# A change to a kernel

A Trainium2 kernel in Tile. Each change is traced through the code before it is run; then its result is given, and at the end why.

## The inputs

From the reference program:

~~~python
kernel_name = 'mk_sandwich_d2_jaxref_r8_d8c273'
~~~

The reference program's inputs, by name, type and shape:

~~~text
L0_attn_x: float32 [4, 1024, 128]
L0_attn_time_decay: float32 [128]
L0_attn_time_first: float32 [128]
L0_attn_time_shift: float32 [1, 1, 128]
L0_attn_Wk: float32 [128, 128]
L0_attn_Wv: float32 [128, 128]
L0_attn_Wr: float32 [128, 128]
L0_attn_Wck: float32 [512, 128]
L0_attn_Wcv: float32 [128, 512]
L0_attn_Wcr: float32 [128, 128]
L0_attn_ln1_w: float32 [128]
L0_attn_ln1_b: float32 [128]
L0_attn_ln2_w: float32 [128]
L0_attn_ln2_b: float32 [128]
L0_ffn_w_gate: float32 [16, 128]
L0_ffn_w1_e: float32 [16, 64, 128]
L0_ffn_w3_e: float32 [16, 64, 128]
L0_ffn_w2_e: float32 [16, 128, 64]
L0_ffn_w1_s: float32 [128, 128]
L0_ffn_w3_s: float32 [128, 128]
L0_ffn_w2_s: float32 [128, 128]
L1_attn_Wq: float32 [128, 128]
L1_attn_Wk: float32 [128, 128]
L1_attn_Wv: float32 [128, 128]
L1_attn_Wbeta: float32 [128, 32]
L1_attn_bbeta: float32 [32]
L1_attn_Wo: float32 [128, 128]
L1_attn_bo: float32 [128]
L1_attn_ln_gamma: float32 [128]
L1_attn_ln_beta: float32 [128]
L1_ffn_attn_norm_w: float32 [128]
L1_ffn_ffn_norm_w: float32 [128]
L1_ffn_wq: float32 [128, 128]
L1_ffn_wk: float32 [32, 128]
L1_ffn_wv: float32 [32, 128]
L1_ffn_wo: float32 [128, 128]
L1_ffn_gate_w: float32 [8, 128]
L1_ffn_expert_w: float32 [8, 128, 128]
~~~

## The kernel

This version passes the check below. Parts that the changes do not touch are left out, as marked.

~~~python
from collections import deque
from contextlib import ExitStack
import numpy as np
import concourse.bass as bass
import concourse.tile as tile
from concourse import mybir
from concourse.masks import make_causal_mask, make_identity
from concourse._compat import with_exitstack
FP = mybir.dt.float32
BF = mybir.dt.bfloat16
AF = mybir.ActivationFunctionType
ALU = mybir.AluOpType
AX = mybir.AxisListType
PSUM = bass.MemoryType.PSUM
P = 128
NB = 4
T = 1024
CH = 512
NH = T // CH
NBLK = T // P
MASKED = -1.0e30
VECS = [
    "time_first", "time_shift", "ln1_w", "ln1_b", "ln2_w", "ln2_b", "bo", "ln_gamma",
    "ln_beta", "attn_norm_w", "ffn_norm_w", "bbeta0", "bbeta1",
]
VI = {n: i for i, n in enumerate(VECS)}
def r3(ap, a):
    return ap.rearrange("p (a b) -> p a b", a=a)
@with_exitstack
def sandwich(ctx: ExitStack, tc: tile.TileContext, x, vecs, cmats, rope, wa, wb, wc, wd, out):
    nc = tc.nc
    const = ctx.enter_context(tc.tile_pool(name="const", bufs=1))
    dram = ctx.enter_context(tc.tile_pool(name="dram", bufs=2, space=bass.MemoryType.DRAM))
    for_a, for_b = ExitStack(), ExitStack()
    pa = for_a.enter_context(tc.tile_pool(name="pa", bufs=1, side="left"))
    pb = for_b.enter_context(tc.tile_pool(name="pb", bufs=1, side="right"))
    nc.scalar.preload_act_table_set("natural_log_exp_and_others")
    cm = const.tile([P, 3 * P + 64], FP, name="cm")
    nc.sync.dma_start(out=cm, in_=cmats)
    center, mean, selden = (cm[:, i * P : (i + 1) * P] for i in range(3))
    into = r3(cm[:, 3 * P :], 2)
    vt = const.tile([P, len(VECS)], FP, name="vt")
    nc.sync.dma_start(out=vt, in_=vecs)
    def vec(name):
        i = VI[name]
        return vt[:, i : i + 1]
    xT = [const.tile([P, T], FP, name=f"xT{b}") for b in range(NB)]
    means = const.tile([P, NB, NBLK], FP, name="means")
    xtok = {}
    def load_x(b, h):
        xt = pa.tile([P, 4, P], FP, tag="xtok", name="xtok", bufs=2)
        nc.sync.dma_start(out=xt, in_=x[b, h * CH : (h + 1) * CH, :].rearrange("(n p) c -> p n c", p=P))
        xtok[b, h] = xt
    load_x(0, 0)
    wat = pa.tile([P, 12, P], FP, name="wat", bufs=1)
    nc.sync.dma_start(out=wat, in_=wa.rearrange("p (a b) -> p a b", a=12))
    load_x(0, 1)
    wbt = pb.tile([P, 3 * 1024 + 3 * 128 + 16], FP, name="wbt")
    nc.sync.dma_start(out=wbt, in_=wb)
    wct = const.tile([P, 4 * P + 32], FP, name="wct", bufs=1)
    nc.sync.dma_start(out=wct, in_=wc)
    ident = const.tile([P, P], FP, name="ident")
    make_identity(nc, ident)
    def filled(val, name):
        t = const.tile([P, 1], FP, name=name)
        nc.gpsimd.memset(t, val)
        return t
    one = filled(1.0, "one")
    eps5 = filled(1e-5, "eps5")
    eps6 = filled(1e-6, "eps6")
    eps10 = filled(1e-10, "eps10")
    eps11 = filled(1e-11, "eps11")
    class Room:
        def __init__(self, pool, stage, bufs, sbuf=None, own=""):
            self.pool, self.stage, self.bufs, self.sbuf, self.own = pool, stage, bufs, sbuf, own
        def __call__(self, shape, name, dt=FP):
            return self.pool.tile(shape, dt, tag="mm" + self.stage, name=name, bufs=self.bufs)
        def scratch(self, tag, shape=(P, CH), bufs=2):
            return self.sbuf.tile(list(shape), FP, tag=tag + self.own, name=tag, bufs=bufs)
    def chunk(h):
        return slice(h * CH, (h + 1) * CH)
    def rstd(var, eps, scale=1.0, to=None):
        r = var if to is None else to
        nc.scalar.activation(r, var, AF.Ln, bias=eps, scale=scale)
        nc.scalar.activation(r, r, AF.Exp, scale=-0.5)
        return r
    def mean_square(pp, src, bias=0.0):
        sq = pp.scratch("rs")
        nc.scalar.activation(sq, src, AF.Square, bias=bias)
        return project(pp, mean, sq, "ln_v")
    def sigmoid(dst, src, plus=0.0):
        nc.vector.tensor_scalar(dst, src, plus, -41.0, ALU.add, ALU.max)
        nc.scalar.activation(dst, dst, AF.Exp, scale=-1.0)
        nc.scalar.activation(dst, dst, AF.Ln, bias=one)
        nc.scalar.activation(dst, dst, AF.Exp, scale=-1.0)
    def project(pp, lhsT, rhs, name):
        ps = pp([P, CH], name)
        nc.tensor.matmul(ps, lhsT=lhsT, rhs=rhs, start=True, stop=True)
        return ps
    def topk(vals, nb, n_e, k, restart, pool):
        v8 = pool.tile([P, nb, 8], FP, name="v8")
        for n in range(nb):
            nc.vector.max(out=v8[:, n, :], in_=vals[:, n, :])
        shape = [P, nb, n_e]
        thr = v8[:, :, k - 1 : k].to_broadcast(shape)
        sel = pool.tile(shape, FP, name="sel")
        nc.vector.tensor_tensor(sel, vals, thr, op=ALU.is_gt)
        eq = pool.tile(shape, FP, name="eq")
        nc.vector.tensor_tensor(eq, vals, thr, op=ALU.is_equal)
        left = pool.tile([P, nb, 1], FP, name="left")
        nc.vector.tensor_reduce(left, sel, AX.X, ALU.add)
        nc.vector.tensor_scalar(left, left, -1.0, float(k), ALU.mult, ALU.add)
        nth = pool.tile(shape, FP, name="nth")
        flat = "p n e -> p (n e)"
        nc.vector.tensor_tensor_scan(
            nth.rearrange(flat), restart.rearrange(flat), eq.rearrange(flat), 0.0,
            op0=ALU.mult, op1=ALU.add,
        )
        nc.vector.tensor_tensor(nth, nth, left.to_broadcast(shape), op=ALU.is_le)
        nc.vector.tensor_mul(eq, eq, nth)
        nc.vector.tensor_add(sel, sel, eq)
        return sel
    def restarts(nb, n_e, pool, name):
        t = pool.tile([P, nb, n_e], FP, name=name, bufs=1)
        nc.gpsimd.memset(t, 1.0)
        nc.gpsimd.memset(t[:, :, 0:1], 0.0)
        return t
    def normalized(w, nb, n_e, plus, pool):
        s = pool.tile([P, nb, 1], FP, name="wsum")
        nc.vector.tensor_reduce(s, w, AX.X, ALU.add)
        if plus:
            nc.vector.tensor_scalar_add(s, s, plus)
        nc.vector.reciprocal(s, s)
        nc.vector.tensor_mul(w, w, s.to_broadcast([P, nb, n_e]))
    nfirst = const.tile([P, 1], FP, name="nfirst")
    nc.gpsimd.tensor_scalar_mul(nfirst, vec("time_first"), -1.0)
    def stage_a(b, pp):
        own = pp.own
        ts = vec("time_shift")
        def buf(tag, shape=(P, CH), bufs=1):
            return pa.tile(list(shape), FP, tag=tag + own, name=tag, bufs=bufs)
        x1 = buf("x1", (P, T))
        h2 = buf("h2", (P, T + 1))
        carry = buf("carry", (P, 4), 2)
        nc.gpsimd.tensor_copy(carry[:, 0:1], ts)
        nc.gpsimd.memset(carry[:, 1:2], 0.0)
        nc.gpsimd.memset(carry[:, 2:3], 1.0)
        nc.gpsimd.memset(carry[:, 3:4], 0.0)
        def chained(tag, which):
            t = buf(tag, (P, CH + 1))
            nc.gpsimd.tensor_copy(t[:, 0:1], carry[:, which : which + 1])
            return t
        def keep(t, which, h):
            if h + 1 < NH:
                nc.gpsimd.tensor_copy(carry[:, which : which + 1], t[:, CH : CH + 1])
        def sigmoid_steps(dst, src, plus=0.0):
            nc.vector.tensor_scalar(dst, src, plus, -41.0, ALU.add, ALU.max)
            yield
            nc.scalar.activation(dst, dst, AF.Exp, scale=-1.0)
            nc.scalar.activation(dst, dst, AF.Ln, bias=one)
            nc.scalar.activation(dst, dst, AF.Exp, scale=-1.0)
            yield
        for h in range(NH):
            c = chunk(h)
            if (b, h) not in xtok:
                load_x(b, h)
            xt = xtok[b, h]
            at = means[:, b, h * 4 : h * 4 + 4]
            nc.vector.tensor_reduce(at, xt, AX.X, ALU.add)
            nc.vector.tensor_scalar_mul(at, at, 1.0 / P)
            nc.gpsimd.tensor_sub(xt, xt, at.unsqueeze(2).to_broadcast([P, 4, P]))
            yield
            pt = pp([P, CH], "x_t")
            for j in range(4):
                nc.tensor.transpose(pt[:, j * P : (j + 1) * P], xt[:, j, :], ident)
            nc.scalar.copy(xT[b][:, c], pt)
            yield
            var = mean_square(pp, xT[b][:, c])
            yield
            rs = rstd(var, eps5, to=pp.scratch("rs"))
            both = rstd(var, eps10, scale=1.0 + 1e-5)
            yield
            nc.gpsimd.tensor_mul(x1[:, c], xT[b][:, c], rs)
            hs = chained("hs", 0)
            nc.vector.scalar_tensor_tensor(
                hs[:, 1:], xT[b][:, c], vec("ln1_w"), both, op0=ALU.mult, op1=ALU.mult
            )
            nc.vector.tensor_scalar_add(hs[:, 1:], hs[:, 1:], vec("ln1_b"))
            keep(hs, 0, h)
            yield
            xxx = buf("xxx")
            nc.gpsimd.tensor_sub(xxx, hs[:, 1:], hs[:, :CH])
            nc.vector.scalar_tensor_tensor(xxx, xxx, ts, hs[:, 1:], op0=ALU.mult, op1=ALU.add)
            yield
            k, v, r = buf("k"), buf("v"), buf("r")
            nc.scalar.copy(k, project(pp, wat[:, 0, :], xxx, "k_ps"))
            nc.vector.tensor_copy(v, project(pp, wat[:, 1, :], xxx, "v_ps"))
            yield
            later_r = sigmoid_steps(r, project(pp, wat[:, 2, :], xxx, "r_ps"))
            mx = chained("mx", 1)
            nc.vector.tensor_tensor_scan(mx[:, 1:], k, k, mx[:, 0:1], op0=ALU.max, op1=ALU.max)
            keep(mx, 1, h)
            yield
            next(later_r)
            d = buf("d")
            nc.gpsimd.tensor_sub(d, mx[:, :CH], mx[:, 1:])
            nc.scalar.activation(d, d, AF.Exp)
            ss = chained("ss", 2)
            nc.gpsimd.tensor_sub(ss[:, 1:], k, mx[:, 1:])
            nc.scalar.activation(ss[:, 1:], ss[:, 1:], AF.Exp)
            yield
            nc.vector.tensor_tensor_scan(ss[:, 1:], d, ss[:, 1:], ss[:, 0:1], op0=ALU.mult, op1=ALU.add)
            keep(ss, 2, h)
            yield from later_r
            nc.scalar.activation(d, ss[:, :CH], AF.Ln)
            yield
            nc.vector.tensor_add(d, d, mx[:, :CH])
            nc.vector.tensor_sub(d, d, k)
            yield
            e1, e2 = mx[:, :CH], k
            nc.vector.tensor_scalar_min(e1, d, 0.0)
            nc.scalar.activation(e1, e1, AF.Exp)
            nc.vector.tensor_scalar_max(e2, d, 0.0)
            nc.scalar.activation(e2, e2, AF.Exp, scale=-1.0)
            yield
            nc.vector.tensor_mul(e2, e2, v)
            aa = chained("aa", 3)
            nc.vector.tensor_tensor_scan(aa[:, 1:], e1, e2, aa[:, 0:1], op0=ALU.mult, op1=ALU.add)
            keep(aa, 3, h)
            yield
            yield from sigmoid_steps(d, d, nfirst)
            o = xxx
            nc.gpsimd.tensor_sub(o, aa[:, :CH], v)
            nc.vector.tensor_mul(o, o, d)
            yield
            nc.gpsimd.tensor_add(o, o, v)
            nc.vector.tensor_mul(o, o, r)
            yield
            nc.gpsimd.tensor_add(x1[:, c], x1[:, c], o)
            yield
            pc_ = project(pp, center, x1[:, c], "ln_c")
            var = mean_square(pp, pc_)
            yield
            rs = rstd(var, eps5, to=pp.scratch("rs"))
            yield
            now = h2[:, 1 + h * CH : 1 + (h + 1) * CH]
            nc.vector.scalar_tensor_tensor(now, pc_, vec("ln2_w"), rs, op0=ALU.mult, op1=ALU.mult)
            nc.vector.tensor_scalar_add(now, now, vec("ln2_b"))
            yield
        nc.gpsimd.tensor_copy(h2[:, 0:1], h2[:, T : T + 1])
        for h in range(NH):
            c = chunk(h)
            now = h2[:, 1 + h * CH : 1 + (h + 1) * CH]
            xx2 = buf("xxx")
            nc.gpsimd.tensor_sub(xx2, h2[:, c], now)
            nc.vector.scalar_tensor_tensor(xx2, xx2, ts, now, op0=ALU.mult, op1=ALU.add)
            yield
            rc = buf("r")
            later_r = sigmoid_steps(rc, project(pp, wat[:, 11, :], xx2, "rc_ps"))
            next(later_r)
            kcs = []
            for j in range(4):
                kc = pa.tile([P, CH], FP, tag="kc", name="kc", bufs=4)
                nc.scalar.activation(kc, project(pp, wat[:, 3 + j, :], xx2, "kc_ps"), AF.Relu)
                nc.scalar.activation(kc, kc, AF.Square)
                kcs.append(kc)
            pv = pp([P, CH], "vv_ps")
            for j in range(4):
                nc.tensor.matmul(pv, lhsT=wat[:, 7 + j, :], rhs=kcs[j], start=(j == 0), stop=(j == 3))
            yield
            yield from later_r
            nc.vector.tensor_mul(rc, pv, rc)
            nc.gpsimd.tensor_add(rc, rc, x1[:, c])
            yield
            pc_ = project(pp, center, rc, "ln_c")
            var = mean_square(pp, pc_)
            yield
            rs = rstd(var, eps5, to=pp.scratch("rs"))
            yield
            nc.vector.tensor_mul(rc, pc_, rs)
            nc.gpsimd.tensor_add(xT[b][:, c], xT[b][:, c], rc)
            yield
    tri = pb.tile([P, 4, 4], FP, name="tri")
# ... lines 284 to 292 left out
    def centered(w3d, n, pool, name):
        m = pool.tile([P, n, 1], FP, name=name, bufs=1)
        nc.vector.tensor_reduce(m, w3d, AX.X, ALU.add)
        nc.vector.tensor_scalar_mul(m, m, 1.0 / P)
        nc.gpsimd.tensor_sub(w3d, w3d, m.to_broadcast([P, n, P]))
    centered(w2, 8, pb, "w2mean")
    centered(w2s.unsqueeze(1), 1, pb, "w2smean")
    ready_b = {}
    def gates_b(b, pp):
        n1 = []
        ready_b[b] = n1, dram.tile([16, 8, T], FP, tag="rows", name="rows")
        for h in range(NH):
            var = mean_square(pp, xT[b][:, chunk(h)])
            yield
            rs = rstd(var, eps5)
            n1.append(pb.tile([P, CH], FP, tag="n1", name="n1", bufs=3))
            nc.vector.tensor_mul(n1[h], xT[b][:, chunk(h)], rs)
            yield
        pg = pp([P, NBLK, 16], "gate_ps")
        for n in range(NBLK):
            nc.tensor.matmul(
                pg[:, n, :], lhsT=n1[n // 4][:, n % 4 * P : (n % 4 + 1) * P], rhs=wgate, start=True, stop=True
            )
        yield
        s = pb.tile([P, NBLK, 16], FP, name="s")
        nc.vector.tensor_scalar_max(s, pg, -87.0)
        nc.scalar.activation(s, s, AF.Exp, scale=-1.0)
        nc.vector.tensor_scalar_add(s, s, 1.0)
        nc.vector.reciprocal(s, s)
        pairs = s.rearrange("p n (a b) -> p (n a) b", b=2)
        hi = pb.tile([P, NBLK * 4, 2], FP, name="hi")
        lo = pb.tile([P, NBLK * 4, 2], FP, name="lo")
# ... lines 325 to 327 left out
        best = pb.tile([P, NBLK * 4], FP, name="best")
        nc.vector.tensor_max(best, hi[:, :, 0], hi[:, :, 1])
        second = pb.tile([P, NBLK * 4], FP, name="second")
        nc.vector.tensor_tensor(second, hi[:, :, 0], hi[:, :, 1], op=ALU.min)
        other = pb.tile([P, NBLK * 4], FP, name="other")
        nc.vector.tensor_max(other, lo[:, :, 0], lo[:, :, 1])
        nc.vector.tensor_max(second, second, other)
        nc.vector.tensor_add(best, best, second)
        shape = [P, NBLK, 4, 4]
        mine = r3(best, NBLK).unsqueeze(3).to_broadcast(shape)
        theirs = r3(best, NBLK).unsqueeze(2).to_broadcast(shape)
        gt = pb.tile(shape, FP, name="gt")
        nc.vector.tensor_tensor(gt, theirs, mine, op=ALU.is_gt)
        ge = pb.tile(shape, FP, name="ge")
        nc.vector.tensor_tensor(ge, theirs, mine, op=ALU.is_equal)
        nc.vector.tensor_mul(ge, ge, tri.unsqueeze(1).to_broadcast(shape))
        nc.vector.tensor_add(gt, gt, ge)
        allowed = pb.tile([P, NBLK, 4], FP, name="allowed")
        nc.vector.tensor_reduce(allowed, gt, AX.X, ALU.add)
        nc.vector.tensor_single_scalar(allowed, allowed, 2.0, op=ALU.is_lt)
        masked = pb.tile([P, NBLK, 16], FP, name="masked")
# ... lines 349 to 355 left out
        for h in range(NH):
# ... lines 357 to 359 left out
            comb = pb.tile([16, CH], FP, tag="comb", name="comb")
# ... lines 361 to 365 left out
    def stage_b(b, pp):
        n1, rows = ready_b.pop(b)
        pairs_of = rows.rearrange("(c e) k t -> c (e k) t", e=2)
        for h in range(NH):
# ... lines 370 to 372 left out
            def add_up(last):
                w, a = hid.pop(0)
                nc.tensor.matmul(py, lhsT=w, rhs=a, start=(w is w2s), stop=last)
            for j in [8, 0, 1, 2, 3, 4, 5, 6, 7]:
# ... lines 377 to 379 left out
                a = pb.tile([P, CH], FP, tag="hid", name="hid", bufs=4)
                nc.vector.tensor_scalar_max(a, pgate, -41.0)
                g = pb.tile([P, CH], FP, tag="g", name="g", bufs=2)
# ... lines 383 to 386 left out
                if not shared:
                    gate = pb.tile([P, CH], FP, tag="gate", name="gate", bufs=3)
# ... lines 389 to 404 left out
    wrot = const.tile([P, 2, P], FP, name="wrot", bufs=1)
    for i in range(2):
        src = wqk[i].rearrange("p (h a d) -> p h a d", a=2, d=4)
        dst = wrot[:, i, :].rearrange("p (h a d) -> p h a d", a=2, d=4)
        nc.gpsimd.tensor_copy(dst[:, :, 0, :], src[:, :, 1, :])
        nc.gpsimd.tensor_copy(dst[:, :, 1, :], src[:, :, 0, :])
    wbrep = const.tile([P, 2, P], FP, name="wbrep", bufs=1)
# ... lines 412 to 417 left out
    gcenter = const.tile([P, P], FP, name="gcenter", bufs=1)
    nc.vector.tensor_scalar_mul(gcenter, center, vec("ln_gamma"))
    less = const.tile([P, 2], FP, name="less", bufs=1)
    with tc.tile_pool(name="pp0", bufs=1, space=PSUM) as pp0:
        for i, name in enumerate(("bo", "ln_beta")):
            ps = pp0.tile([P, 1], FP, name="less_ps", bufs=1)
# ... lines 424 to 427 left out
    LAG = 8
    def wait_for_it():
        for _ in range(LAG):
            yield
    def mean_square_steps(pp, src):
        sq = pp.scratch("rs")
        nc.scalar.activation(sq, src, AF.Square)
        yield
        yield
        ps = project(pp, mean, sq, "ln_v")
        yield
        return ps
    def stage_c(b, pp, banks=None):
        own = {"n": 0}
        def state(i):
            if banks is None:
                return pc.tile([P, CH], FP, tag=f"st{i}", name=f"st{i}")
            tags = ["qs", "st0", "qs", "st1", "qs", "beta0", "qs", "st0", "qs", "st1", "beta1", "phi0"]
            tag = tags[own["n"] % len(tags)]
            own["n"] += 1
            return pc.tile([P, CH], FP, tag=tag, name=f"st{i}", bufs={"qs": 5, "st0": 2, "st1": 2}.get(tag, 1))
        behind_c = pc.tile([P, 2, 9], FP, tag="behind_c", name="behind_c")
        for h in range(NH):
            c = chunk(h)
            n2 = pc.tile([P, CH], FP, tag="n2", name="n2", bufs=1)
            if banks is None:
                phi = [pc.tile([P, CH], FP, tag=f"phi{i}", name=f"phi{i}", bufs=1) for i in range(2)]
                beta = [pc.tile([P, CH], FP, tag=f"beta{i}", name=f"beta{i}", bufs=1) for i in range(2)]
            else:
                phi = [
                    banks.tile([P, CH], FP, tag="q", name="q_phi"),
                    pc.tile([P, CH], FP, tag="phi1", name="phi1", bufs=1),
                ]
                beta = [banks.tile([P, CH], FP, tag=f"beta{i}", name=f"beta{i}_ps") for i in range(2)]
            turn = pc.tile([P, 2, CH], FP, tag="turn", name="turn", bufs=1)
# ... lines 463 to 470 left out
            v = pc.tile([P, CH], FP, tag="o", name="v")
            nc.scalar.copy(v, pv)
            yield
            rows = dram.tile([P, CH], FP, tag="v", name="v_rows")
            nc.sync.dma_start(out=rows, in_=v)
            by_e = rows.rearrange("(h e) t -> e h t", e=8)
            for i in range(2):
                straight = project(pp, wqk[i], n2, "qk_ps")
                yield
                u = pc.tile([P, CH], FP, tag="u", name="u", bufs=1)
                w = pc.tile([P, CH], FP, tag="w", name="w", bufs=1)
# ... lines 482 to 507 left out
            def fetch(e):
                values[e] = pc.tile([P, CH], FP, tag="vrep", name="vrep", bufs=3)
                nc.sync.dma_start(out=values[e], in_=by_e[e].unsqueeze(1).to_broadcast([16, 8, CH]))
            def keyed(e):
                kvs[e] = pc.tile([P, CH], FP, tag="kv", name="kv")
                nc.gpsimd.tensor_mul(kvs[e], values.pop(e), k)
            def scan(e, i):
                if i == 0:
                    sts[e] = [state(m) for m in range(2)]
                before = behind_c[:, i, e : e + 1]
                nc.vector.tensor_tensor_scan(
                    sts[e][i], beta[i], kvs[e], before if h else 0.0, op0=ALU.mult, op1=ALU.add,
                )
            def add(e):
                s0, s1 = sts.pop(e)
                if h + 1 < NH:
                    for i, st in enumerate((s0, s1)):
                        nc.scalar.copy(behind_c[:, i, e : e + 1], st[:, CH - 1 : CH])
                if banks is None:
                    sums_e[e] = [pc.tile([P, CH], FP, tag="qs", name="qs", bufs=5)]
                    nc.gpsimd.tensor_add(sums_e[e][0], s0, s1)
                else:
                    sums_e[e] = [s0, s1]
            def times_q(e):
                for s_ in sums_e[e]:
                    nc.vector.tensor_mul(s_, s_, q)
# ... lines 534 to 536 left out
            for n, e in enumerate(order + [None, None, None]):
# ... lines 538 to 545 left out
                yield
                if 1 <= n <= len(order):
                    add(order[n - 1])
                yield
                if 2 <= n <= len(order) + 1:
                    times_q(order[n - 2])
                yield
                if n == 3:
                    den = pp([P, CH], "den_ps")
                    parts = sums_e.pop(8)
                    for m, s_ in enumerate(parts):
                        nc.tensor.matmul(den, lhsT=selden, rhs=s_, start=(m == 0), stop=(m == len(parts) - 1))
                    yield
                    qz = pc.tile([P, CH], FP, tag="qz", name="qz", bufs=1)
                    nc.scalar.activation(qz, den, AF.Ln, bias=eps6)
                    nc.scalar.activation(qz, qz, AF.Exp, scale=-1.0)
                if n in ((7, 11) if banks is None else (6, 10)):
                    part = n // 8
                    pn = pp([P, CH], "num_ps")
                    four = [sums_e.pop(4 * part + e4) for e4 in range(4)]
                    for m in range(len(four[0])):
                        for e4 in range(4):
                            nc.tensor.matmul(
                                pn[32 * e4 : 32 * e4 + 32, :], lhsT=into[:, part, :], rhs=four[e4][m],
                                start=(m == 0), stop=(m == len(four[0]) - 1),
                            )
                    yield
                    o = pc.tile([P, CH], FP, tag="o", name="o")
                    nc.vector.tensor_mul(o, pn, qz)
                    os.append(o)
            yield
            po = pp([P, CH], "o_ps")
            for i in range(2):
                nc.tensor.matmul(po, lhsT=wo_c, rhs=os[i], start=(i == 0), stop=(i == 1))
            yield
            hh = pc.tile([P, CH], FP, tag="u", name="hh", bufs=1)
            nc.vector.scalar_tensor_tensor(hh, po, bo_c, n2, op0=ALU.add, op1=ALU.add)
            yield
            var = yield from mean_square_steps(pp, hh)
            rs = rstd(var, eps5)
            yield
            nc.vector.tensor_mul(hh, hh, rs)
            yield
            yield
            pg = project(pp, gcenter, hh, "g_ps")
            yield
            ho = pc.tile([P, CH], FP, tag="w", name="ho", bufs=1)
            nc.scalar.activation(ho, pg, AF.Identity, bias=beta_c)
            yield
            var = yield from mean_square_steps(pp, ho)
            rs = rstd(var, eps5)
            yield
            nc.vector.tensor_mul(ho, ho, rs)
            yield
            yield
            nc.gpsimd.tensor_add(xT[b][:, c], xT[b][:, c], ho)
            yield
    def whole(steps):
        for _ in steps:
            pass
    pp_c = ctx.enter_context(tc.tile_pool(name="pp1c", bufs=1, space=PSUM))
    banks_b, banks_a, banks_q = ExitStack(), ExitStack(), ExitStack()
    pp_b = banks_b.enter_context(tc.tile_pool(name="pp1b", bufs=1, space=PSUM))
    pp_a = banks_a.enter_context(tc.tile_pool(name="pp1a", bufs=1, space=PSUM))
    SIDE, BEHIND = 3, 12
    rooms_a = [Room(pp_a, "a", 3, pa, f"_{i}") for i in range(SIDE)]
    room_b = Room(pp_b, "b", 3, pb)
    running, waiting = [], list(range(NB))
    count = 0
    while running or waiting:
        if waiting and (len(running) == 0 or (len(running) < SIDE and count >= BEHIND)):
            b = waiting.pop(0)
            running.append(stage_a(b, rooms_a[b % SIDE]))
            count = 0
        running = [g for g in running if not next(g, True)]
        count += 1
    banks_a.close()
    for_a.close()
    pc = ctx.enter_context(tc.tile_pool(name="pc", bufs=2, side="left", reuse_waits="tile"))
    room_c = Room(pp_c, "c", 2, pc)
    def experts_b(b):
        ahead = gates_b(b + 1, room_b) if b + 1 < NB else iter(())
        for n, _ in enumerate(stage_b(b, room_b)):
            if n in (3, 5) or 10 < n < 18:
                next(ahead, None)
        whole(ahead)
    pp_q = banks_q.enter_context(tc.tile_pool(name="pp1q", bufs=1, space=PSUM, reuse_waits="tile"))
# ... lines 633 to 635 left out
    pk = ctx.enter_context(tc.tile_pool(name="pk", bufs=1, side="left", reuse_waits="tile"))
    pe = ctx.enter_context(tc.tile_pool(name="pe", bufs=2, side="left", reuse_waits="tile"))
    room_f = room_c
    wdt = pk.tile([P, 128 + 32 + 32 + 128 + 8], FP, name="wdt")
    nc.sync.dma_start(out=wdt, in_=wd[:, 0:328])
    identb = pk.tile([P, P], BF, name="identb")
    nc.gpsimd.tensor_copy(identb, ident)
    later = pk.tile([P, 4, P], BF, name="later")
    m = pe.tile([P, P], FP, tag="a", name="m", bufs=1)
# ... lines 645 to 649 left out
    QSCALE = float(1.0 / np.sqrt(8).astype(np.float32))
    KROWS, ROWS = 72, 75
    keys_r = [pk.tile([P, NH, 4, CH], BF, name=f"keys_r{i}") for i in range(2)]
    for kr in keys_r:
        nc.gpsimd.memset(kr[64:128], -1.0)
    def parts3(dst, src):
        nc.gpsimd.tensor_sub(src, src, dst[:, 0])
        nc.gpsimd.tensor_copy(dst[:, 1], src)
        nc.gpsimd.tensor_sub(dst[:, 2], src, dst[:, 1])
    n3s, qrs, vas, drams, sums, pavs = {}, {}, {}, {}, {}, {}
    held = deque()
    behind_it = deque()
    moving = deque()
    now, due = [0], []
    def later_on(ticks, fn):
        due.append((now[0] + ticks, fn))
    def heads(b, h):
        c = chunk(h)
        if h == 0:
            vas[b] = pe.tile([P, NBLK, 4, 32], FP, tag="va", name="va")
            nc.gpsimd.memset(vas[b], 0.0)
            nc.gpsimd.memset(vas[b][:, :, :, 8:9], 1.0)
            drams[b] = (
                dram.tile([NH, 3, P, CH], BF, tag="dq", name="dq"),
                dram.tile([NH, 3, 32, CH], BF, tag="dk", name="dk"),
            )
        dq, dk = drams[b]
        n3 = n3s[b, h] = pe.tile([P, CH], FP, tag="n3", name="n3", bufs=4)
        a = pe.tile([P, CH], FP, tag="a", name="a", bufs=1)
        var = yield from mean_square_steps(room_f, xT[b][:, c])
        rs = rstd(var, eps5, to=room_f.scratch("rs"))
        both = rstd(var, eps11, scale=1.0 + 1e-6)
        yield
        nc.gpsimd.tensor_mul(n3, xT[b][:, c], rs)
        nc.vector.scalar_tensor_tensor(a, xT[b][:, c], vec("attn_norm_w"), both, op0=ALU.mult, op1=ALU.mult)
        yield
        yield
        for w, n, scale, to, name in (
            (wdt[:, 128:160], 32, 1.0, dk, "k"), (wdt[:, 0:128], P, QSCALE, dq, "q"),
        ):
# ... lines 690 to 692 left out
            whole_ = pe.tile([n, CH], FP, tag="whole", name=name + "w", bufs=1)
            part = pe.tile([n, 3, CH], BF, tag="part", name=name + "p", bufs=2)
# ... lines 695 to 702 left out
        pv = room_f([P, 4, 32], "v_ps")
# ... lines 704 to 709 left out
    def spread(b, h):
        dq, dk = drams[b]
        kr = keys_r[b % 2]
        qr = qrs[b, h] = pe.tile([P, 16, CH], BF, tag="qr", name="qr")
# ... lines 714 to 725 left out
    def maxima(b, i):
# ... lines 727 to 731 left out
        ms = pe.tile([P, 2, 16], FP, tag="ms", name="ms", bufs=3)
# ... lines 733 to 746 left out
        def early(h):
            sc = to_max([P, CH], "sm")
            nc.tensor.matmul(sc, lhsT=qr[0:KROWS, h, tb], rhs=kr[0:KROWS, 0, h // 4, :], start=True, stop=True)
            nc.vector.tensor_reduce(ms[:, 1, h : h + 1], sc, AX.X, ALU.max)
        def rows():
            mp = pe.tile([P, 3, 16], BF, tag="mp", name="mp", bufs=3)
            left = pe.tile([P, 16], FP, tag="ml", name="ml", bufs=3)
# ... lines 754 to 760 left out
            def turned():
                pm = to_max([48, P], "m_ps", BF)
                nc.tensor.transpose(pm, mp.rearrange("p i h -> p (i h)"), identb)
                def kept():
                    mt = pe.tile([48, P], BF, tag="mt", name="mt", bufs=3)
                    nc.vector.tensor_copy(mt, pm)
                    def placed():
                        for k in range(3):
                            nc.sync.dma_start(
                                out=qr[KROWS + k : KROWS + k + 1, :, tb], in_=mt[16 * k : 16 * k + 16, :]
                            )
                        placed_rows.add((b, i))
                    later_on(3, placed)
# ... lines 774 to 779 left out
    def weighted(b, i):
        qr, kr, va = qrs[b, i // 4], keys_r[b % 2], vas[b]
        tb = slice(i % 4 * P, (i % 4 + 1) * P)
        def products():
            for _ in range(4):
                j, g, pr = held.popleft()[1:]
                if (j, g) == (0, 0):
                    pavs[b, i] = pp([P, CH], "av")
                nc.tensor.matmul(
                    pavs[b, i][32 * g : 32 * g + 32, :], lhsT=va[:, j, g, :], rhs=pr, start=(j == 0), stop=(j == i),
                )
            if j == i:
                later_on(1, finish)
        def unit(j, g):
# ... lines 794 to 798 left out
            pr = pd.tile([P, CH], FP, tag="pr", name="pr", bufs=10)
# ... lines 800 to 809 left out
        def finish():
            av = pd.tile([P, CH], FP, tag="avs", name="av_sb")
            nc.scalar.copy(av, pavs.pop((b, i)))
            if i % 4 == 0:
                sums[b, i // 4] = dram.tile([4, 4, 9, CH], FP, tag="sums", name="sums")
            to = sums[b, i // 4].rearrange("g r d t -> g d r t")
            def stored():
                for g in range(4):
                    nc.sync.dma_start(out=to[g][:, :, tb], in_=r3(av[32 * g : 32 * g + 9, :], 4))
                if i % 4 == 3:
                    behind_it.append(experts(b, i // 4))
            later_on(4, stored)
        return [lambda j=j, g=g: unit(j, g) for j in range(i + 1) for g in range(4)]
    def project_out(b, h):
        n3, of = n3s[b, h], sums.pop((b, h))
        num = pd.tile([P, CH], FP, tag="share", name="num", bufs=3)
        den = pd.tile([P, CH], FP, tag="every", name="den", bufs=4)
        heads_of = of.rearrange("g r d t -> (g r) d t")
        nc.sync.dma_start(out=den, in_=heads_of[:, 8:9].to_broadcast([16, 8, CH]))
        nc.sync.dma_start(out=num, in_=heads_of[:, 0:8])
        yield from wait_for_it()
        nc.scalar.activation(den, den, AF.Ln)
        nc.scalar.activation(den, den, AF.Exp, scale=-1.0)
# ... lines 833 to 842 left out
    def experts(b, h):
        yield from wait_for_it()
        yield from project_out(b, h)
        c = chunk(h)
        hT = n3s[b, h]
        n4 = pd.tile([P, CH], FP, tag="n4", name="n4", bufs=1)
        var = yield from mean_square_steps(room_f, hT)
        rs = rstd(var, eps6)
# ... lines 851 to 858 left out
        lg = pd.tile([P, 4, 8], FP, name="lg")
# ... lines 860 to 862 left out
        top = pd.tile([P, 4, 1], FP, name="top")
# ... lines 864 to 874 left out
        pt = room_f([8, CH], "comb_ps")
# ... lines 876 to 878 left out
        comb = pd.tile([8, CH], FP, tag="last", name="comb", bufs=1)
# ... lines 880 to 882 left out
        row = dram.tile([8, CH], FP, tag="row", name="row")
# ... lines 884 to 886 left out
        def spread_gate():
            every = pd.tile([P, CH], FP, tag="every", name="every", bufs=4)
            nc.sync.dma_start(out=every, in_=row[len(gates)].partition_broadcast(P))
            gates.append(every)
        for e in range(4):
            spread_gate()
        yield from wait_for_it()
        y = room_f([P, CH], "y")
        nc.tensor.matmul(y, lhsT=center, rhs=hT, start=True, stop=False)
        shares = []
        def weigh():
            shares.append(pd.tile([P, CH], FP, tag="share", name="share", bufs=3))
            nc.gpsimd.tensor_mul(shares[-1], n4, gates[len(shares) - 1])
# ... lines 900 to 913 left out
        var = yield from mean_square_steps(room_f, n4)
        rs = rstd(var, eps5)
# ... lines 916 to 925 left out
        last = pd.tile([P, 4, P], FP, tag="last", name="last", bufs=1)
        nc.vector.tensor_add(last, px, means[:, b, h * 4 : h * 4 + 4].unsqueeze(2).to_broadcast([P, 4, P]))
        for _ in range(4):
# ... lines 929 to 933 left out
    AHEAD = 2
# ... lines 935 to 944 left out
        done = 0
# ... lines 946 to 953 left out
    def front():
        for b in range(1, NB):
            if b >= 2:
                yield from stage_c(b, room_f)
            for h in range(NH):
                yield from heads(b, h)
                ready.add((b, h))
    coming = front()
    PER_TICK, PER_TICK_BEHIND = 0.5, 0.65
    owed = [0.0, 0.0]
    def advance():
        if next(coming, True):
            owed[0] = -1.0e9
    def tick():
        now[0] += 1
        while due and min(due, key=lambda d: d[0])[0] <= now[0]:
# ... lines 970 to 992 left out
    pd = ctx.enter_context(tc.tile_pool(name="pd", bufs=2, side="right", reuse_waits="tile"))
    pm, ps, pav = (
        ctx.enter_context(tc.tile_pool(name="pp2" + n, bufs=1, space=PSUM, reuse_waits="tile")) for n in "msd"
    )
    to_max, scores, pp = Room(pm, "m", 3), Room(ps, "s", 2), Room(pav, "d", 1)
    wexp = pd.tile([P, 8, P], FP, name="wexp", bufs=1)
# ... lines 999 to 1053 left out
    def rows(w):
        return w.reshape(-1, P, w.shape[1]).transpose(1, 0, 2).reshape(P, -1)
# ... lines 1056 to 1063 left out
    def by_d(w):
        return w.reshape(P, -1, 8).transpose(0, 2, 1).reshape(P, -1)
# ... lines 1066 to 1073 left out
def kernel(**inputs):
# ... lines 1075 to 1078 left out
    for name, a in _arrays(inputs).items():
        a = np.ascontiguousarray(a)
        arrays[f"in_{name}_dram"] = a
        args.append(nc.dram_tensor(f"in_{name}_dram", a.shape, mybir.dt.from_np(a.dtype), kind="ExternalInput").ap())
    out = nc.dram_tensor("out_0_dram", (NB, T, P), FP, kind="ExternalOutput").ap()
# ... lines 1084 to 1088 left out
~~~

## The check

Each version is built for the chip and then run in the instruction-level simulator with its race detector on. The run must end, and the outputs must be finite and agree with the reference within bounds. A version can fail by a data race, a semaphore race, a deadlock, NaN or inf, wrong values, a read of memory that it has not written, or a refusal by the build. The simulator fills memory that was never written with NaN and refuses most reads of bytes that still belong to an earlier tile. Tile gives a tile its slot at its first write; tiles of one tag take their slots in the order in which the code first writes them, while other ready work may be reordered; a deadlock over slots is found when the kernel is built.

## Change 1, to the kernel above

~~~diff
--- before.py
+++ after.py
@@ -71,12 +71,12 @@
     eps10 = filled(1e-10, "eps10")
     eps11 = filled(1e-11, "eps11")
     class Room:
-        def __init__(self, pool, stage, bufs, sbuf=None, own=""):
-            self.pool, self.stage, self.bufs, self.sbuf, self.own = pool, stage, bufs, sbuf, own
+        def __init__(self, pool, stage, bufs, sbuf=None, kept=2):
+            self.pool, self.stage, self.bufs, self.sbuf, self.kept = pool, stage, bufs, sbuf, kept
         def __call__(self, shape, name, dt=FP):
             return self.pool.tile(shape, dt, tag="mm" + self.stage, name=name, bufs=self.bufs)
-        def scratch(self, tag, shape=(P, CH), bufs=2):
-            return self.sbuf.tile(list(shape), FP, tag=tag + self.own, name=tag, bufs=bufs)
+        def scratch(self, tag, shape=(P, CH)):
+            return self.sbuf.tile(list(shape), FP, tag=tag, name=tag, bufs=self.kept)
     def chunk(h):
         return slice(h * CH, (h + 1) * CH)
     def rstd(var, eps, scale=1.0, to=None):
@@ -134,152 +134,159 @@
         nc.vector.tensor_mul(w, w, s.to_broadcast([P, nb, n_e]))
     nfirst = const.tile([P, 1], FP, name="nfirst")
     nc.gpsimd.tensor_scalar_mul(nfirst, vec("time_first"), -1.0)
-    def stage_a(b, pp):
-        own = pp.own
-        ts = vec("time_shift")
-        def buf(tag, shape=(P, CH), bufs=1):
-            return pa.tile(list(shape), FP, tag=tag + own, name=tag, bufs=bufs)
-        x1 = buf("x1", (P, T))
-        h2 = buf("h2", (P, T + 1))
-        carry = buf("carry", (P, 4), 2)
-        nc.gpsimd.tensor_copy(carry[:, 0:1], ts)
-        nc.gpsimd.memset(carry[:, 1:2], 0.0)
-        nc.gpsimd.memset(carry[:, 2:3], 1.0)
-        nc.gpsimd.memset(carry[:, 3:4], 0.0)
+    SETS, SEQS = 3, 3
+    ts = vec("time_shift")
+    of_sequence = {}
+    def sigmoid_steps(dst, src, plus=0.0):
+        nc.vector.tensor_scalar(dst, src, plus, -41.0, ALU.add, ALU.max)
+        yield
+        nc.scalar.activation(dst, dst, AF.Exp, scale=-1.0)
+        nc.scalar.activation(dst, dst, AF.Ln, bias=one)
+        nc.scalar.activation(dst, dst, AF.Exp, scale=-1.0)
+        yield
+    def time_mixing(b, h, pp):
+        own = f"_{(NH * b + h) % SETS}"
+        def buf(tag, shape=(P, CH)):
+            return pa.tile(list(shape), FP, tag=tag + own, name=tag, bufs=1)
+        if h == 0:
+            x1, h2, carry = (
+                pa.tile([P, n], FP, tag=f"{tag}_{b % SEQS}", name=tag, bufs=1)
+                for tag, n in (("x1", T), ("h2", T + 1), ("carry", 4))
+            )
+            of_sequence[b] = x1, h2, carry
+            nc.gpsimd.tensor_copy(carry[:, 0:1], ts)
+            nc.gpsimd.memset(carry[:, 1:2], 0.0)
+            nc.gpsimd.memset(carry[:, 2:3], 1.0)
+            nc.gpsimd.memset(carry[:, 3:4], 0.0)
+        x1, h2, carry = of_sequence[b]
         def chained(tag, which):
             t = buf(tag, (P, CH + 1))
             nc.gpsimd.tensor_copy(t[:, 0:1], carry[:, which : which + 1])
             return t
-        def keep(t, which, h):
+        def keep(t, which):
             if h + 1 < NH:
                 nc.gpsimd.tensor_copy(carry[:, which : which + 1], t[:, CH : CH + 1])
-        def sigmoid_steps(dst, src, plus=0.0):
-            nc.vector.tensor_scalar(dst, src, plus, -41.0, ALU.add, ALU.max)
-            yield
-            nc.scalar.activation(dst, dst, AF.Exp, scale=-1.0)
-            nc.scalar.activation(dst, dst, AF.Ln, bias=one)
-            nc.scalar.activation(dst, dst, AF.Exp, scale=-1.0)
-            yield
-        for h in range(NH):
-            c = chunk(h)
-            if (b, h) not in xtok:
-                load_x(b, h)
-            xt = xtok[b, h]
-            at = means[:, b, h * 4 : h * 4 + 4]
-            nc.vector.tensor_reduce(at, xt, AX.X, ALU.add)
-            nc.vector.tensor_scalar_mul(at, at, 1.0 / P)
-            nc.gpsimd.tensor_sub(xt, xt, at.unsqueeze(2).to_broadcast([P, 4, P]))
-            yield
-            pt = pp([P, CH], "x_t")
-            for j in range(4):
-                nc.tensor.transpose(pt[:, j * P : (j + 1) * P], xt[:, j, :], ident)
-            nc.scalar.copy(xT[b][:, c], pt)
-            yield
-            var = mean_square(pp, xT[b][:, c])
-            yield
-            rs = rstd(var, eps5, to=pp.scratch("rs"))
-            both = rstd(var, eps10, scale=1.0 + 1e-5)
-            yield
-            nc.gpsimd.tensor_mul(x1[:, c], xT[b][:, c], rs)
-            hs = chained("hs", 0)
-            nc.vector.scalar_tensor_tensor(
-                hs[:, 1:], xT[b][:, c], vec("ln1_w"), both, op0=ALU.mult, op1=ALU.mult
-            )
-            nc.vector.tensor_scalar_add(hs[:, 1:], hs[:, 1:], vec("ln1_b"))
-            keep(hs, 0, h)
-            yield
-            xxx = buf("xxx")
-            nc.gpsimd.tensor_sub(xxx, hs[:, 1:], hs[:, :CH])
-            nc.vector.scalar_tensor_tensor(xxx, xxx, ts, hs[:, 1:], op0=ALU.mult, op1=ALU.add)
-            yield
-            k, v, r = buf("k"), buf("v"), buf("r")
-            nc.scalar.copy(k, project(pp, wat[:, 0, :], xxx, "k_ps"))
-            nc.vector.tensor_copy(v, project(pp, wat[:, 1, :], xxx, "v_ps"))
-            yield
-            later_r = sigmoid_steps(r, project(pp, wat[:, 2, :], xxx, "r_ps"))
-            mx = chained("mx", 1)
-            nc.vector.tensor_tensor_scan(mx[:, 1:], k, k, mx[:, 0:1], op0=ALU.max, op1=ALU.max)
-            keep(mx, 1, h)
-            yield
-            next(later_r)
-            d = buf("d")
-            nc.gpsimd.tensor_sub(d, mx[:, :CH], mx[:, 1:])
-            nc.scalar.activation(d, d, AF.Exp)
-            ss = chained("ss", 2)
-            nc.gpsimd.tensor_sub(ss[:, 1:], k, mx[:, 1:])
-            nc.scalar.activation(ss[:, 1:], ss[:, 1:], AF.Exp)
-            yield
-            nc.vector.tensor_tensor_scan(ss[:, 1:], d, ss[:, 1:], ss[:, 0:1], op0=ALU.mult, op1=ALU.add)
-            keep(ss, 2, h)
-            yield from later_r
-            nc.scalar.activation(d, ss[:, :CH], AF.Ln)
-            yield
-            nc.vector.tensor_add(d, d, mx[:, :CH])
-            nc.vector.tensor_sub(d, d, k)
-            yield
-            e1, e2 = mx[:, :CH], k
-            nc.vector.tensor_scalar_min(e1, d, 0.0)
-            nc.scalar.activation(e1, e1, AF.Exp)
-            nc.vector.tensor_scalar_max(e2, d, 0.0)
-            nc.scalar.activation(e2, e2, AF.Exp, scale=-1.0)
-            yield
-            nc.vector.tensor_mul(e2, e2, v)
-            aa = chained("aa", 3)
-            nc.vector.tensor_tensor_scan(aa[:, 1:], e1, e2, aa[:, 0:1], op0=ALU.mult, op1=ALU.add)
-            keep(aa, 3, h)
-            yield
-            yield from sigmoid_steps(d, d, nfirst)
-            o = xxx
-            nc.gpsimd.tensor_sub(o, aa[:, :CH], v)
-            nc.vector.tensor_mul(o, o, d)
-            yield
-            nc.gpsimd.tensor_add(o, o, v)
-            nc.vector.tensor_mul(o, o, r)
-            yield
-            nc.gpsimd.tensor_add(x1[:, c], x1[:, c], o)
-            yield
-            pc_ = project(pp, center, x1[:, c], "ln_c")
-            var = mean_square(pp, pc_)
-            yield
-            rs = rstd(var, eps5, to=pp.scratch("rs"))
-            yield
-            now = h2[:, 1 + h * CH : 1 + (h + 1) * CH]
-            nc.vector.scalar_tensor_tensor(now, pc_, vec("ln2_w"), rs, op0=ALU.mult, op1=ALU.mult)
-            nc.vector.tensor_scalar_add(now, now, vec("ln2_b"))
-            yield
-        nc.gpsimd.tensor_copy(h2[:, 0:1], h2[:, T : T + 1])
-        for h in range(NH):
-            c = chunk(h)
-            now = h2[:, 1 + h * CH : 1 + (h + 1) * CH]
-            xx2 = buf("xxx")
-            nc.gpsimd.tensor_sub(xx2, h2[:, c], now)
-            nc.vector.scalar_tensor_tensor(xx2, xx2, ts, now, op0=ALU.mult, op1=ALU.add)
-            yield
-            rc = buf("r")
-            later_r = sigmoid_steps(rc, project(pp, wat[:, 11, :], xx2, "rc_ps"))
-            next(later_r)
-            kcs = []
-            for j in range(4):
-                kc = pa.tile([P, CH], FP, tag="kc", name="kc", bufs=4)
-                nc.scalar.activation(kc, project(pp, wat[:, 3 + j, :], xx2, "kc_ps"), AF.Relu)
-                nc.scalar.activation(kc, kc, AF.Square)
-                kcs.append(kc)
-            pv = pp([P, CH], "vv_ps")
-            for j in range(4):
-                nc.tensor.matmul(pv, lhsT=wat[:, 7 + j, :], rhs=kcs[j], start=(j == 0), stop=(j == 3))
-            yield
-            yield from later_r
-            nc.vector.tensor_mul(rc, pv, rc)
-            nc.gpsimd.tensor_add(rc, rc, x1[:, c])
-            yield
-            pc_ = project(pp, center, rc, "ln_c")
-            var = mean_square(pp, pc_)
-            yield
-            rs = rstd(var, eps5, to=pp.scratch("rs"))
-            yield
-            nc.vector.tensor_mul(rc, pc_, rs)
-            nc.gpsimd.tensor_add(xT[b][:, c], xT[b][:, c], rc)
-            yield
+        c = chunk(h)
+        xt = xtok.pop((b, h))
+        at = means[:, b, h * 4 : h * 4 + 4]
+        nc.vector.tensor_reduce(at, xt, AX.X, ALU.add)
+        nc.vector.tensor_scalar_mul(at, at, 1.0 / P)
+        nc.gpsimd.tensor_sub(xt, xt, at.unsqueeze(2).to_broadcast([P, 4, P]))
+        yield
+        pt = pp([P, CH], "x_t")
+        for j in range(4):
+            nc.tensor.transpose(pt[:, j * P : (j + 1) * P], xt[:, j, :], ident)
+        nc.scalar.copy(xT[b][:, c], pt)
+        if NH * b + h + 2 < NB * NH:
+            load_x(*divmod(NH * b + h + 2, NH))
+        yield
+        var = mean_square(pp, xT[b][:, c])
+        yield
+        rs = rstd(var, eps5, to=pp.scratch("rs"))
+        both = rstd(var, eps10, scale=1.0 + 1e-5)
+        yield
+        nc.gpsimd.tensor_mul(x1[:, c], xT[b][:, c], rs)
+        hs = chained("hs", 0)
+        nc.vector.scalar_tensor_tensor(
+            hs[:, 1:], xT[b][:, c], vec("ln1_w"), both, op0=ALU.mult, op1=ALU.mult
+        )
+        nc.vector.tensor_scalar_add(hs[:, 1:], hs[:, 1:], vec("ln1_b"))
+        keep(hs, 0)
+        yield
+        xxx = buf("xxx")
+        nc.gpsimd.tensor_sub(xxx, hs[:, 1:], hs[:, :CH])
+        nc.vector.scalar_tensor_tensor(xxx, xxx, ts, hs[:, 1:], op0=ALU.mult, op1=ALU.add)
+        yield
+        k, v, r = buf("k"), buf("v"), buf("r")
+        nc.scalar.copy(k, project(pp, wat[:, 0, :], xxx, "k_ps"))
+        nc.vector.tensor_copy(v, project(pp, wat[:, 1, :], xxx, "v_ps"))
+        yield
+        later_r = sigmoid_steps(r, project(pp, wat[:, 2, :], xxx, "r_ps"))
+        mx = chained("mx", 1)
+        nc.vector.tensor_tensor_scan(mx[:, 1:], k, k, mx[:, 0:1], op0=ALU.max, op1=ALU.max)
+        keep(mx, 1)
+        yield
+        next(later_r)
+        d = buf("d")
+        nc.gpsimd.tensor_sub(d, mx[:, :CH], mx[:, 1:])
+        nc.scalar.activation(d, d, AF.Exp)
+        ss = chained("ss", 2)
+        nc.gpsimd.tensor_sub(ss[:, 1:], k, mx[:, 1:])
+        nc.scalar.activation(ss[:, 1:], ss[:, 1:], AF.Exp)
+        yield
+        nc.vector.tensor_tensor_scan(ss[:, 1:], d, ss[:, 1:], ss[:, 0:1], op0=ALU.mult, op1=ALU.add)
+        keep(ss, 2)
+        yield from later_r
+        nc.scalar.activation(d, ss[:, :CH], AF.Ln)
+        yield
+        nc.vector.tensor_add(d, d, mx[:, :CH])
+        nc.vector.tensor_sub(d, d, k)
+        yield
+        e1, e2 = mx[:, :CH], k
+        nc.vector.tensor_scalar_min(e1, d, 0.0)
+        nc.scalar.activation(e1, e1, AF.Exp)
+        nc.vector.tensor_scalar_max(e2, d, 0.0)
+        nc.scalar.activation(e2, e2, AF.Exp, scale=-1.0)
+        yield
+        nc.vector.tensor_mul(e2, e2, v)
+        aa = chained("aa", 3)
+        nc.vector.tensor_tensor_scan(aa[:, 1:], e1, e2, aa[:, 0:1], op0=ALU.mult, op1=ALU.add)
+        keep(aa, 3)
+        yield
+        yield from sigmoid_steps(d, d, nfirst)
+        o = xxx
+        nc.gpsimd.tensor_sub(o, aa[:, :CH], v)
+        nc.vector.tensor_mul(o, o, d)
+        yield
+        nc.gpsimd.tensor_add(o, o, v)
+        nc.vector.tensor_mul(o, o, r)
+        yield
+        nc.gpsimd.tensor_add(x1[:, c], x1[:, c], o)
+        yield
+        pc_ = project(pp, center, x1[:, c], "ln_c")
+        var = mean_square(pp, pc_)
+        yield
+        rs = rstd(var, eps5, to=pp.scratch("rs"))
+        yield
+        now = h2[:, 1 + h * CH : 1 + (h + 1) * CH]
+        nc.vector.scalar_tensor_tensor(now, pc_, vec("ln2_w"), rs, op0=ALU.mult, op1=ALU.mult)
+        nc.vector.tensor_scalar_add(now, now, vec("ln2_b"))
+        yield
+    def channel_mixing(b, h, pp):
+        x1, h2, _ = of_sequence[b]
+        if h == 0:
+            nc.gpsimd.tensor_copy(h2[:, 0:1], h2[:, T : T + 1])
+        c = chunk(h)
+        now = h2[:, 1 + h * CH : 1 + (h + 1) * CH]
+        xx2 = pa.tile([P, CH], FP, tag="xx2", name="xx2", bufs=2)
+        nc.gpsimd.tensor_sub(xx2, h2[:, c], now)
+        nc.vector.scalar_tensor_tensor(xx2, xx2, ts, now, op0=ALU.mult, op1=ALU.add)
+        yield
+        rc = pa.tile([P, CH], FP, tag="rc", name="rc", bufs=2)
+        later_r = sigmoid_steps(rc, project(pp, wat[:, 11, :], xx2, "rc_ps"))
+        next(later_r)
+        kcs = []
+        for j in range(4):
+            kc = pa.tile([P, CH], FP, tag="kc", name="kc", bufs=4)
+            nc.scalar.activation(kc, project(pp, wat[:, 3 + j, :], xx2, "kc_ps"), AF.Relu)
+            nc.scalar.activation(kc, kc, AF.Square)
+            kcs.append(kc)
+        pv = pp([P, CH], "vv_ps")
+        for j in range(4):
+            nc.tensor.matmul(pv, lhsT=wat[:, 7 + j, :], rhs=kcs[j], start=(j == 0), stop=(j == 3))
+        yield
+        yield from later_r
+        nc.vector.tensor_mul(rc, pv, rc)
+        nc.gpsimd.tensor_add(rc, rc, x1[:, c])
+        yield
+        pc_ = project(pp, center, rc, "ln_c")
+        var = mean_square(pp, pc_)
+        yield
+        rs = rstd(var, eps5, to=pp.scratch("rs"))
+        yield
+        nc.vector.tensor_mul(rc, pc_, rs)
+        nc.gpsimd.tensor_add(xT[b][:, c], xT[b][:, c], rc)
+        yield
     tri = pb.tile([P, 4, 4], FP, name="tri")
     nc.gpsimd.memset(tri, 0.0)
     for g in range(1, 4):
@@ -607,17 +614,28 @@
     banks_b, banks_a, banks_q = ExitStack(), ExitStack(), ExitStack()
     pp_b = banks_b.enter_context(tc.tile_pool(name="pp1b", bufs=1, space=PSUM))
     pp_a = banks_a.enter_context(tc.tile_pool(name="pp1a", bufs=1, space=PSUM))
-    SIDE, BEHIND = 3, 12
-    rooms_a = [Room(pp_a, "a", 3, pa, f"_{i}") for i in range(SIDE)]
+    rooms_a = Room(pp_a, "a", 3, pa, 6), Room(pp_c, "c", 2, pa, 6)
     room_b = Room(pp_b, "b", 3, pb)
-    running, waiting = [], list(range(NB))
-    count = 0
-    while running or waiting:
-        if waiting and (len(running) == 0 or (len(running) < SIDE and count >= BEHIND)):
-            b = waiting.pop(0)
-            running.append(stage_a(b, rooms_a[b % SIDE]))
-            count = 0
-        running = [g for g in running if not next(g, True)]
+    BEHIND = 6
+    running = []
+    done = set()
+    coming_a = [(b, h) for b in range(NB) for h in range(NH)]
+    count = BEHIND
+    while running or coming_a:
+        if coming_a and count >= BEHIND:
+            b, h = coming_a[0]
+            free = sum(kind == "time" for kind, *_ in running) < SETS
+            if free and (b < SEQS or {("mix", b - SEQS, k) for k in range(NH)} <= done):
+                running.append(("time", b, h, time_mixing(b, h, rooms_a[0])))
+                coming_a.pop(0)
+                count = 0
+        for item in list(running):
+            kind, b, h, steps = item
+            if next(steps, True):
+                running.remove(item)
+                done.add((kind, b, h))
+                if kind == "time" and {("time", b, k) for k in range(NH)} <= done:
+                    running += [("mix", b, k, channel_mixing(b, k, rooms_a[1])) for k in range(NH)]
         count += 1
     banks_a.close()
     for_a.close()
~~~

### Trace

1. The hunks, in order.
- `Room`: `scratch` drops the per-room suffix; tag `rs` becomes one tag in `pa` with `bufs=self.kept`.
- `stage_a` splits into `time_mixing(b, h)` and `channel_mixing(b, h)`. Chunk buffers take the suffix `(NH*b+h) % 3`. `x1`, `h2`, `carry` take the suffix `b % 3`, `carry` goes from 2 bufs to 1. `xtok` is popped, and loaded two chunks ahead. New tags `xx2` and `rc` have 2 bufs each.
- Driver: time mixing uses `pp_a` tag `mma` (3 slots), channel mixing uses `pp_c` tag `mmc` (2 slots), `rs` gets 6 bufs, `BEHIND` goes from 12 to 6, and both halves of a sequence run side by side.

2. Steps of `time_mixing`, numbered by `next` from 1:
- 3: `ln_v` written. 4: `rs`, `both` in place. 5: `chained("hs")`, `keep(hs)`, last read of `ln_v`.
- 8: `r_ps` written, `chained("mx")`, `keep(mx)`. 9: `r_ps` read, `chained("ss", 2)`. 10: the scan and `keep(ss, 2)`.
- 14: `chained("aa")`, `keep(aa)`. 20: `ln_c` and `ln_v`. 22: `now` written. 23: exhaustion.

3. Driver by hand. Chunk 0 = (0,0) starts at tick 0, chunk 1 at tick 6, chunk 2 at tick 12. At tick 18 three run, so `free` is false. Chunk 0 ends at tick 22, so chunk 3 starts at 23. Chunk 1 ends at 28, chunk 4 starts at 29 and chunk 5 at 35. The mixes of b=0 are appended at tick 28 and first stepped at 29.

4. Is `carry` read before the earlier half writes it? The latest link is `ss`: (b,0) keeps it at step 10, and (b,1) reads it at step 9. With a gap of 6 ticks, (0,1) step 9 is tick 14 and (0,0) step 10 is tick 9. `count >= BEHIND` forces a gap of at least 6 for every pair, so all four columns are written first in program order. `keep` is guarded by `h + 1 < NH`, so (b,1) never overwrites it.

5. Slot reuse in SBUF.
- Suffix `_0` goes from chunk 0 to chunk 3. All time generators have 23 steps and end in start order, and `free` admits chunk n+3 only once chunk n has left `running`.
- `x1_0`, `h2_0`, `carry_0` go to b=3 only when `{("mix", b - SEQS, k)...} <= done`.
- `xtok` has 2 bufs. Chunk 0 loads index 2, `divmod(2, 2) = (1, 0)`, after its own transposes. The last load is index 7, from chunk 5, and every pop finds its key.
- `h2[:, 0:1]` is copied from `h2[:, T:T+1]` in mix (b,0) step 1, after (b,1) step 22 wrote columns 513 to 1024. Mix (b,1) reads `h2[:, 512:1024]`, written by both halves.
None of these reads precedes its write.

6. SBUF in `pa`, in 2 KiB units per partition. The three sets and the three `x1`/`h2` are unchanged in count. `rs` was 3 suffixes × 2 bufs = 6 and is 6 now. `xx2` and `rc` add 4, which is 8 KiB. `pb` is partly left out, so the total cannot be formed. PSUM is 2 + 3 + 3 = 8 banks as before, since `mmc` already belongs to `pp_c` with `bufs=2`.

7. Tag `mma`, 3 slots, up to three time generators. Live spans: `x_t` step 2, `ln_v` 3 to 5, `k_ps`/`v_ps` step 7, `r_ps` 8 to 9, `ln_c` 20 to 22, second `ln_v` 20 to 21.
- Tick 19: chunk 0 is at step 20, chunk 1 at 14, chunk 2 at 8. Live: `ln_c`, `ln_v`, `r_ps`, which is 3 of 3. They free at ticks 20, 20 and 21 with no new request.
- Tick 25: chunk 1 is at step 20 (2 slots), chunk 3 at step 3 (`ln_v`). Again 3.
- Tick 31: chunk 2 at 20, chunk 3 at 9 reads `r_ps`, chunk 4 at 3 asks a fourth. The read of `r_ps` stands earlier in `running` order, so that slot frees without the new tile.
This tag is tight, but no cycle appears on these ticks.

8. Tag `mmc`, 2 slots, two mix generators. `running += [("mix", b, k, ...) for k in range(NH)]` puts A = (0,0) and B = (0,1) in lockstep, A before B on each tick.
- Step 2, A: `rc_ps` is read at once by `next(later_r)`. Each `kc_ps` is read at once by the Relu. Then `pv = pp([P, CH], "vv_ps")` is written. Its only reader, `nc.vector.tensor_mul(rc, pv, rc)`, is at step 4, so `pv_A` holds one slot.
- Step 2, B: `rc_ps` and the four `kc_ps` pass one at a time through the other slot. B's `kc` slots free once the `pv_A` matmuls have read them. `pv_B` takes the second slot.
- Step 4: both `pv` are read. These reads need no new `mmc` tile, so both slots free.

9. Step 5 of the mix: `pc_ = project(pp, center, rc, "ln_c")` then `var = mean_square(pp, pc_)`. A writes `pc_A` and `var_A`, which fill both slots. B writes `pc_B` and `var_B`. Step 6 is `rstd(var, eps5, to=pp.scratch("rs"))`, whose first activation reads `var`. Step 7 is `nc.vector.tensor_mul(rc, pc_, rs)`, the last read of `pc_`. Does B's request close a cycle?
- In program order four tiles are wanted at once from two slots.
- `var_A` is released by A's `Ln`, which needs only `var_A` and an `rs` slot. `pc_A` is released by A's multiply, which needs only A's `rs`. Neither depends on B's data.

10. What could chain A behind B is first-write order inside tag `rs`. The code writes `sq_A` (step 5), `sq_B` (step 5), `rs_A` (step 6), `rs_B`. `mean_square` takes `sq = pp.scratch("rs")`, the same tag as `to=pp.scratch("rs")`. So `rs_A` is first written only after `sq_B`. Following it:
- `sq_B` is `Square` of `pc_B`, and needs `pc_B`.
- `pc_B` needs an `mmc` slot, and comes after `pc_A` and `var_A` in that tag's order. Both slots are held.
- `var_A` frees only by the `Ln` that first writes `rs_A`. `pc_A` frees only after `rs_A`.
- `rs_A` waits for `sq_B`.
The cycle is closed. Six `rs` bufs do not open it, because the constraint is order and not count. In the earlier code the mix used three `mma` slots, the halves ran one after the other, and each room had its own `rs` tag.

11. Operands. `nc.vector.tensor_mul(rc, pc_, rs)` has one PSUM input. The Trainium skill, PSUM — Partial Sum Buffer, bars GpSimd from PSUM; the GpSimd lines touch `x1`, `h2`, `carry`, `xx2`, `rc`, `xT` and other tiles, all in SBUF. No manual waits are removed. `room_b` and `room_c` keep `kept=2`; their users are partly left out and are not traced.

12. Weighing. The slot cycle on `mmc` through the order of tag `rs` arises at mix step 5 of b=0 on every schedule, and slot deadlocks are found at build. The 8 KiB growth is a possible refusal only, with no total to support it. Values would be right if the kernel ran. The forecast is a deadlock reported when the kernel is built.

Verdict before the run: it deadlocks (chance of passing: 10 in 100).

### Result

The version deadlocked.

~~~text
DeadlockException: Deadlock detected!
Tile ln_c_593 (needed by I-594, InstMatmult from kernel.py::98) is waiting for a slot of tag 'mmc' of pool 'pp1c' (bufs=2); all of that tag's slots are held by ln_c_587, ln_v_591.
If the tiles on a line above must be live at the same time, raise bufs= for their tag or give some of them another tag.
  line 1102, in kernel: with tile.TileContext(nc) as tc:
~~~

## Trying a fix

Steps 9 and 10 found it: `ln_c_587` and `ln_v_591` are the first half's `pc_` and `var`, holding both `mmc` slots; `ln_c_593` is the second half's `pc_`. The lockstep start set it off. A repair needs the first half's `rs` written before the second's `sq`, without extra banks.

~~~diff
--- before.py
+++ after.py
@@ -255,4 +255,7 @@
     def channel_mixing(b, h, pp):
         x1, h2, _ = of_sequence[b]
+        if h == 1:
+            for _ in range(4):
+                yield
         if h == 0:
             nc.gpsimd.tensor_copy(h2[:, 0:1], h2[:, T : T + 1])
~~~

The second half now reaches step 2 just after the first half's step 6 has read `var`. Its `rc_ps`, `kc_ps` and `pv` fit beside `pc_`, which frees one tick later. Each mix pair needs 12 ticks, and by hand count these are 29 to 40, 46 to 57 and 58 to 69, so pairs do not overlap. Chunk 6 still starts at 46. The remaining risk is the unproved SBUF total, with 8 KiB added, or a fault hidden until now. Chance of passing: 83 in 100.

The patched version passed the check.

The run confirms that delaying the second half's mix by four steps lets the version build and pass; the patched version was not run on a chip. It cures the cycle and gives up the second half's lockstep start. Of each pair's 12 ticks, three still have both halves at work: the first half's steps 5 to 7 beside the second half's first three working steps. "A repair needs" is too strong: a separate tag for the `to=pp.scratch("rs")` results could also break the order, though no run tested it. The forecast's tick ranges cover three of the four mix pairs; the last runs from 75 to 86. The pass shows that the added 8 KiB fits.

## Why change 1 failed

The check's own text gives the rule that decides the case: tiles of one tag are first written in the order of the code, so a free buf does not let a later tile pass an earlier one. Before the change each sequence ran its halves in turn, so a half's `rs` always came before the next half's `sq`, and each room had its own tag for them.

The deadlock is raised at `with tile.TileContext(nc) as tc:`.

On a chip. The build stops while the instructions are being ordered, so no program exists and nothing reaches a chip.

The trace in hindsight. Steps 9 and 10 decided the case, and both hold: step 9 showed no data dependence between the halves, and step 10 found the write order in tag `rs` that closes the cycle. The 23 steps and ticks 22, 23, 28, 29 and 35 recount correctly.

Step 6 lacked the left-out `pb` lines. The patched version keeps `xx2` and `rc` and builds, so the 8 KiB is not a fault. Step 7 sampled three ticks of `mma`; the patched version keeps that tag's schedule and passes. Step 11 left the users of `room_b` and `room_c` untraced, and they pass there too. Step 12's "Values would be right" could not be run for the failing version; the patched version's values agree with the reference.

To carry over. When a change interleaves generators that share a tag, count the tiles live at each step against `bufs`. Where a tile must wait for a slot, check whether the instruction that frees that slot first writes a tile whose own tag's order puts it behind a tile that depends on the waiting one.
